# A change to a kernel

A Trainium2 kernel in Tile for eight cores. Each change is traced through the code before it is run; then its result is given, and at the end why.

## The inputs

From the reference program:

~~~python
kernel_name = 'mk_decoder_postln_d1_seqx_r4_0f1b91'
~~~

The reference program's inputs, by name, type and shape, before any split over the cores:

~~~text
x: bfloat16 [16, 256, 512]
ctx_2048: bfloat16 [16, 256, 512]
L0_attn_Wq: bfloat16 [512, 2048]
L0_attn_bq: bfloat16 [2048]
L0_attn_Wk: bfloat16 [512, 512]
L0_attn_bk: bfloat16 [512]
L0_attn_Wv: bfloat16 [512, 512]
L0_attn_bv: bfloat16 [512]
L0_attn_Wo: bfloat16 [2048, 512]
L0_attn_bo: bfloat16 [512]
L0_xattn_w: bfloat16 [512]
L0_xattn_u: bfloat16 [512]
L0_ffn_W: bfloat16 [512, 512]
L0_ffn_bias: bfloat16 [512]
L0_ffn_rw1: bfloat16 [64, 512]
L0_ffn_rb1: bfloat16 [64]
L0_ffn_rw2: bfloat16 [32, 64]
L0_ffn_rb2: bfloat16 [32]
L0_ffn_A: bfloat16 [16, 16, 512]
L0_ffn_B: bfloat16 [16, 512, 16]
L0_ffn_gates: bfloat16 [16]
~~~

## The kernel

This version passes the check below.

~~~python
import numpy as np
import ml_dtypes
import concourse.bass as bass
from concourse import mybir
from concourse.kernels.custom_comms.mesh import tile_mesh_allgather_device
BF = mybir.dt.bfloat16
F = mybir.dt.float32
U32 = mybir.dt.uint32
A = mybir.ActivationFunctionType
OP = mybir.AluOpType
RG = [list(range(8))]
SH = ("core_a", "core_b", "hbm")
H, HKV, D, G = 16, 4, 128, 4
SCALE = 0.25
EPS = 1e-5
def input_shard_spec():
    return {"x": (SH, None, None), "ctx_2048": (SH, None, None)}
def _consts():
    d = np.arange(128)
    eye = np.eye(128)
    rot = np.zeros((128, 128))
    rot[d[0::2], d[1::2]] = -1.0
    rot[d[1::2], d[0::2]] = 1.0
    theta = 1.0 / 10000.0 ** (np.arange(0, 128, 2, dtype=np.float64) / 128)
    ang = np.arange(256)[None, :] * np.repeat(theta, 2)[:, None]
    e0 = np.zeros((128, 128))
    e0[0, :] = 1.0
    iota = np.broadcast_to(np.repeat(np.arange(16), 16)[None, :], (128, 256))
    return np.concatenate([eye, rot, rot.T, e0, np.cos(ang), np.sin(ang), iota], axis=1).astype(ml_dtypes.bfloat16)
def kernel(tc, ins, outs):
    nc = tc.nc
    V, S, T, P, SY = nc.vector, nc.scalar, nc.tensor, nc.gpsimd, nc.sync
    with tc.sbuf_pool(name="cst", bufs=1) as cs, tc.sbuf_pool(name="wk", bufs=2) as wk, \
            tc.sbuf_pool(name="act", bufs=3) as ac, \
            tc.psum_pool(name="mm", bufs=4) as pm, tc.psum_pool(name="po", bufs=1) as po, \
            tc.psum_pool(name="tp", bufs=2) as tpp:
        S.preload_act_table_set("natural_log_exp_and_others")
        cst = cs.tile([128, 1280], BF, name="cst")
        xT = cs.tile([128, 4, 512], BF, tag="sC", name="xT")
        SY.dma_start_transpose(out=xT[:], in_=ins["x"][:].flatten_outer_dims())
        wk_s = cs.tile([128, 4, 512], BF, tag="sA", name="wk_s")
        SY.dma_start(out=wk_s[:], in_=ins["L0_attn_Wk"][:].rearrange("(n p) c -> p n c", p=128))
        SY.dma_start(out=cst[:], in_=nc.inline_tensor(_consts(), name="tables")[:])
        vec = cs.tile([32, 128], BF, name="vec")
        V.memset(vec[:], 0.0)
        S.dma_start(out=vec[0:16, :], in_=ins["L0_attn_bq"][:].rearrange("(h d) -> h d", d=128))
        S.dma_start(out=vec[16:20, :], in_=ins["L0_attn_bk"][:].rearrange("(h d) -> h d", d=128))
        S.dma_start(out=vec[20:24, :], in_=ins["L0_xattn_w"][:].rearrange("(h d) -> h d", d=128))
        S.dma_start(out=vec[24:28, :], in_=ins["L0_xattn_u"][:].rearrange("(h d) -> h d", d=128))
        S.dma_start(out=vec[28:29, 0:64], in_=ins["L0_ffn_rb1"][:].unsqueeze(0))
        wv_s = cs.tile([128, 4, 512], BF, tag="sB", name="wv_s")
        SY.dma_start(out=wv_s[:], in_=ins["L0_attn_Wv"][:].rearrange("(n p) c -> p n c", p=128))
        rowb = cs.tile([128, 3, 512], BF, name="rowb")
        V.memset(rowb[:], 0.0)
        for i, n in enumerate(("L0_attn_bv", "L0_attn_bo", "L0_ffn_bias")):
            S.dma_start(out=rowb[0:1, i, :], in_=ins[n][:].unsqueeze(0))
        wq_s = cs.tile([128, 4, 4, 512], BF, tag="bA", name="wq_s")
        for g in range(4):
            SY.dma_start(out=wq_s[:, g], in_=ins["L0_attn_Wq"][:, g * 512:(g + 1) * 512].rearrange("(n p) c -> p n c", p=128))
        xn = cs.tile([128, 4, 512], BF, name="xn")
        SY.dma_start(out=xn[:], in_=ins["x"][:].flatten_outer_dims().rearrange("(n p) c -> p n c", p=128))
        wo_s = cs.tile([128, 16, 512], BF, tag="bB", name="wo_s")
        for q in range(2):
            SY.dma_start(out=wo_s[:, q * 8:(q + 1) * 8, :], in_=ins["L0_attn_Wo"][q * 1024:(q + 1) * 1024, :].rearrange("(n p) c -> p n c", p=128))
        vT = cs.tile([128, 4, 512], BF, name="vT")
        SY.dma_start_transpose(out=vT[:], in_=ins["ctx_2048"][:].flatten_outer_dims())
        wT = cs.tile([128, 4, 512], BF, name="wT")
        SY.dma_start_transpose(out=wT[:], in_=ins["L0_ffn_W"][:])
        aT = cs.tile([128, 4, 256], BF, name="aT")
        SY.dma_start_transpose(out=aT[:], in_=ins["L0_ffn_A"][:].flatten_outer_dims())
        r1T = cs.tile([128, 4, 64], BF, name="r1T")
        SY.dma_start_transpose(out=r1T[:], in_=ins["L0_ffn_rw1"][:])
        bsb = cs.tile([128, 16, 4, 16], BF, name="bsb")
        SY.dma_start(out=bsb[:], in_=ins["L0_ffn_B"][:].rearrange("e (p j) r -> p e j r", j=4))
        rw2 = cs.tile([32, 64], BF, name="rw2")
        SY.dma_start(out=rw2[:], in_=ins["L0_ffn_rw2"][:])
        rg = cs.tile([128, 2, 16], BF, name="rg")
        SY.dma_start(out=rg[64:65, 0, :], in_=ins["L0_ffn_rb2"][0:16].unsqueeze(0))
        SY.dma_start(out=rg[64:65, 1, :], in_=ins["L0_ffn_gates"][:].unsqueeze(0))
        eye, rot, rotT, e0 = (cst[:, i * 128:(i + 1) * 128] for i in range(4))
        cosb = cst[:, 512:768].unsqueeze(1).to_broadcast([128, 2, 256])
        sinb = cst[:, 768:1024].unsqueeze(1).to_broadcast([128, 2, 256])
        iota = cst[:, 1024:1280]
        def mm(shape=(128, 512), dt=F):
            return pm.tile(list(shape), dt, tag="mm", name="mm")
        epst = cs.tile([128, 1], F, name="epst")
        V.memset(epst[:], EPS)
        vp = tpp.tile([128, 32], BF, tag="tp", name="vp")
        T.transpose(vp[:], vec[:], eye[0:32, 0:32])
        vc = cs.tile([128, 32], F, name="vc")
        V.tensor_copy(out=vc[:], in_=vp[:])
        cn = cs.tile([128, 4], F, name="cn")
        V.tensor_tensor(out=cn[:], in0=vc[:, 20:24], in1=vc[:, 24:28], op=OP.add)
        V.tensor_scalar(out=cn[:], in0=cn[:], scalar1=-1.0, scalar2=None, op0=OP.mult)
        kr = cs.tile([128, 4, 512], BF, name="kr")
        krr = cs.tile([128, 4, 512], BF, name="krr")
        for j in range(4):
            p = mm()
            for c in range(4):
                T.matmul(p[:], lhsT=wk_s[:, c, j * 128:(j + 1) * 128], rhs=xT[:, c, :], start=(c == 0), stop=(c == 3))
            kb = wk.tile([128, 2, 256], BF, tag="kb", name="kb")
            S.activation(out=kb[:], in_=p[:].rearrange("p (b t) -> p b t", b=2), func=A.Identity, bias=vc[:, 16 + j:17 + j])
            kc = wk.tile([128, 2, 256], BF, tag="kc", name="kc")
            ks = wk.tile([128, 2, 256], BF, tag="ks", name="ks")
            V.tensor_tensor(out=kc[:], in0=kb[:], in1=cosb, op=OP.mult)
            V.tensor_tensor(out=ks[:], in0=kb[:], in1=sinb, op=OP.mult)
            p1 = mm()
            T.matmul(p1[:], lhsT=eye, rhs=kc[:].rearrange("p b t -> p (b t)"), start=True, stop=False)
            T.matmul(p1[:], lhsT=rotT, rhs=ks[:].rearrange("p b t -> p (b t)"), start=False, stop=True)
            V.tensor_copy(out=kr[:, j, :], in_=p1[:])
            p2 = mm()
            T.matmul(p2[:], lhsT=rot, rhs=kc[:].rearrange("p b t -> p (b t)"), start=True, stop=False)
            T.matmul(p2[:], lhsT=eye, rhs=ks[:].rearrange("p b t -> p (b t)"), start=False, stop=True)
            S.activation(out=krr[:, j, :], in_=p2[:], func=A.Copy)
        va = cs.tile([128, 4, 4, 130], BF, name="va")
        V.memset(va[:, :, :, 128:130], 1.0)
        for tt in range(4):
            p = mm()
            for c in range(4):
                T.matmul(p[:], lhsT=xT[:, c, tt * 128:(tt + 1) * 128], rhs=wv_s[:, c, :], start=(c == 0), stop=False)
            T.matmul(p[:], lhsT=e0, rhs=rowb[:, 0, :], start=False, stop=True)
            S.activation(out=va[:, tt, :, 0:128], in_=p[:].rearrange("p (j d) -> p j d", j=4), func=A.Copy)
        bp = cs.tile([128, 2, 128, 4], BF, name="bp")
        def prep_ffn():
            for hf in range(2):
                tp = tpp.tile([128, 4, 128], BF, tag="tp", name="tpB")
                for o4 in range(4):
                    src = wk.tile([128, 128], BF, tag="bsrc", name="bsrc")
                    P.tensor_copy(out=src[:].rearrange("p (e r) -> p e r", r=16), in_=bsb[:, hf * 8:(hf + 1) * 8, o4, :])
                    T.transpose(tp[:, o4, :], src[:], eye)
                V.tensor_copy(out=bp[:, hf].rearrange("p a j -> p j a"), in_=tp[:])
            tp = tpp.tile([64, 32], BF, tag="tp", name="tpR")
            T.transpose(tp[:], rw2[:], eye[0:32, 0:32])
            V.memset(r2[64:128, :], 0.0)
            V.tensor_copy(out=r2[0:64, :], in_=tp[:, 0:16])
            V.tensor_tensor(out=r2[64:65, :], in0=rg[64:65, 0, :], in1=rg[64:65, 1, :], op=OP.add)
            for k in range(2):
                V.memset(hs[k][64:128, :], 0.0)
                V.memset(hs[k][64:65, :], 1.0)
        r2 = cs.tile([128, 16], BF, name="r2")
        hs = [cs.tile([128, 128], BF, name=f"hs{k}") for k in range(2)]
        qc = cs.tile([128, 4, 4, 2, 256], BF, name="qc")
        qs = cs.tile([128, 4, 4, 2, 256], BF, name="qs")
        def qproj(j):
            for g in range(4):
                h = g * 4 + j
                p = mm()
                for c in range(4):
                    T.matmul(p[:], lhsT=wq_s[:, g, c, j * 128:(j + 1) * 128], rhs=xT[:, c, :], start=(c == 0), stop=(c == 3))
                qb = ac.tile([128, 2, 256], BF, tag="qb", name="qb")
                S.activation(out=qb[:], in_=p[:].rearrange("p (b t) -> p b t", b=2), func=A.Identity, bias=vc[:, h:h + 1])
                V.tensor_tensor(out=qc[:, j, g], in0=qb[:], in1=cosb, op=OP.mult)
                V.tensor_tensor(out=qs[:, j, g], in0=qb[:], in1=sinb, op=OP.mult)
        on = [cs.tile([128, 4, 4, 128], BF, name=f"on{tt}") for tt in range(4)]
        lsum = cs.tile([128, 4, 16], F, name="lsum")
        def attn(b, j):
            P0 = ac.tile([128, 4, 256], BF, tag="P0", name="P0", bufs=2)
            P1 = ac.tile([128, 4, 128], BF, tag="P1", name="P1", bufs=2)
            for st, gs in ((0, 0), (0, 2), (1, 0)):
                p = mm()
                if st == 0:
                    rc, rs = qc[:, j, gs:gs + 2, b, :], qs[:, j, gs:gs + 2, b, :]
                    dst = P0[:, gs:gs + 2, :]
                    pv = p[:].rearrange("p (g t) -> p g t", g=2)
                else:
                    rc, rs = qc[:, j, :, b, 128:256], qs[:, j, :, b, 128:256]
                    dst = P1[:]
                    pv = p[:].rearrange("p (g t) -> p g t", g=4)
                s0 = b * 256 + st * 128
                T.matmul(pv, lhsT=kr[:, j, s0:s0 + 128], rhs=rc, start=True, stop=False)
                T.matmul(pv, lhsT=krr[:, j, s0:s0 + 128], rhs=rs, start=False, stop=True)
                S.activation(out=dst, in_=pv, func=A.Exp, scale=SCALE)
                if st == 1:
                    P.affine_select(out=P1[:], in_=P1[:], pattern=[[0, 4], [1, 128]], compare_op=OP.is_ge, fill=0.0, base=0, channel_multiplier=-1)
                elif gs == 2:
                    P.affine_select(out=P0[:, :, 0:128], in_=P0[:, :, 0:128], pattern=[[0, 4], [1, 128]], compare_op=OP.is_ge, fill=0.0, base=0, channel_multiplier=-1)
            for th in (1, 0):
                tt = b * 2 + th
                o = po.tile([128, 4, 256], F, tag="o", name="o")
                for g in range(4):
                    if th == 0:
                        T.matmul(o[:, g, 0:129], lhsT=P0[:, g, 0:128], rhs=va[:, b * 2, j, 0:129], start=True, stop=True)
                    else:
                        T.matmul(o[:, g, 0:129], lhsT=P0[:, g, 128:256], rhs=va[:, b * 2, j, 0:129], start=True, stop=False)
                        T.matmul(o[:, g, 0:129], lhsT=P1[:, g, :], rhs=va[:, b * 2 + 1, j, 0:129], start=False, stop=True)
                rl = ac.tile([128, 4], F, tag="rl", name="rl")
                V.reciprocal(rl[:], o[:, :, 128])
                V.tensor_tensor(out=on[tt][:, :, j, :], in0=o[:, :, 0:128], in1=rl[:].unsqueeze(2).to_broadcast([128, 4, 128]), op=OP.mult)
        def ln(ps, out):
            st = wk.tile([128, 6], F, tag="st", name="st")
            mv = wk.tile([128, 2], F, tag="mv", name="mv")
            V.bn_stats(out=st[:], in_=ps)
            V.bn_aggr(out=mv[:], in_=st[:])
            lv = wk.tile([128, 1], F, tag="lv", name="lv")
            S.activation(out=lv[:], in_=mv[:, 1:2], func=A.Ln, bias=epst[:])
            rs = wk.tile([128, 1], F, tag="rs", name="rs")
            S.activation(out=rs[:], in_=lv[:], func=A.Exp, scale=-0.5)
            nm = wk.tile([128, 1], F, tag="nm", name="nm")
            V.scalar_tensor_tensor(out=nm[:], in0=mv[:, 0:1], scalar=-1.0, in1=rs[:], op0=OP.mult, op1=OP.mult)
            S.activation(out=out, in_=ps, func=A.Identity, scale=rs[:], bias=nm[:])
        x1a = cs.tile([128, 4, 512], BF, tag="sA", name="x1a")
        x1 = [x1a[:, tt, :] for tt in range(4)]
        x1Ta = cs.tile([128, 4, 4, 128], BF, tag="sC", name="x1Ta")
        x1T = [x1Ta[:, tt] for tt in range(4)]
        def attn_out(tt):
            oT = wk.tile([128, 16, 128], BF, tag="oT", name="oT")
            for q in range(2):
                tp = tpp.tile([128, 8, 128], BF, tag="tp", name="tpo")
                for i in range(8):
                    h = q * 8 + i
                    T.transpose(tp[:, i, :], on[tt][:, h // 4, h % 4, :], eye)
                if q == 0:
                    V.tensor_copy(out=oT[:, 0:8, :], in_=tp[:])
                else:
                    S.activation(out=oT[:, 8:16, :], in_=tp[:], func=A.Copy)
            p = mm()
            T.matmul(p[:], lhsT=eye, rhs=xn[:, tt, :], start=True, stop=False)
            T.matmul(p[:], lhsT=e0, rhs=rowb[:, 1, :], start=False, stop=False)
            for h in range(16):
                T.matmul(p[:], lhsT=oT[:, h, :], rhs=wo_s[:, h, :], start=False, stop=(h == 15))
            ln(p[:], x1[tt][:])
            tp = tpp.tile([128, 4, 128], BF, tag="tp", name="tpx")
            for c in range(4):
                T.transpose(tp[:, c, :], x1[tt][:, c * 128:(c + 1) * 128], eye)
            V.tensor_copy(out=x1T[tt][:], in_=tp[:])
        prev = {}
        x2a = cs.tile([128, 4, 512], BF, tag="sB", name="x2a")
        x2 = [x2a[:, tt, :] for tt in range(4)]
        x2T = [cs.tile([128, 4, 128], BF, name=f"x2T_{tt}") for tt in range(4)]
        def wkv(tt):
            b, th = tt // 2, tt % 2
            lo = 0
            o_ = wk.tile([128, 4, 129], F, tag="ob", name="ob")
            p_ = wk.tile([128, 4, 129], F, tag="pb", name="pb")
            q_ = wk.tile([128, 4, 129], F, tag="qbs", name="qbs")
            for t_, init, pv in zip((o_, p_, q_), (-1e38, 0.0, 0.0), prev.get(b, (None,) * 3)):
                if th == 0:
                    V.memset(t_[:, :, 0:1], init)
                else:
                    V.tensor_copy(out=t_[:, :, 0:1], in_=pv[:, :, 128:129])
            prev[b] = (o_, p_, q_)
            k = x1T[tt]
            v = vT[:, :, tt * 128:(tt + 1) * 128]
            for c in range(4):
                V.tensor_tensor_scan(out=o_[:, c, lo + 1:lo + 129], data0=k[:, c, :], data1=vc[:, 20 + c:21 + c].to_broadcast([128, 128]),
                                     initial=o_[:, c, lo:lo + 1], op0=OP.max, op1=OP.add)
            dl = wk.tile([128, 4, 128], F, tag="dl", name="dl")
            P.tensor_tensor(out=dl[:], in0=k[:], in1=o_[:, :, lo:lo + 128], op=OP.subtract)
            dx = wk.tile([128, 4, 128], F, tag="dx", name="dx")
            V.tensor_scalar(out=dx[:], in0=dl[:], scalar1=0.0, scalar2=None, op0=OP.max)
            e2 = wk.tile([128, 4, 128], BF, tag="e2", name="e2")
            a2 = dx
            ff = wk.tile([128, 4, 128], F, tag="ff", name="ff")
            S.activation(out=a2[:], in_=dx[:], func=A.Exp, scale=-1.0)
            for c in range(4):
                S.activation(out=ff[:, c, :], in_=dl[:, c, :], func=A.Exp, scale=-1.0, bias=cn[:, c:c + 1])
            V.tensor_scalar(out=dl[:], in0=dl[:], scalar1=0.0, scalar2=None, op0=OP.min)
            S.activation(out=e2[:], in_=dl[:], func=A.Exp)
            ev = wk.tile([128, 4, 128], BF, tag="ev", name="ev")
            V.tensor_tensor(out=ev[:], in0=e2[:], in1=v, op=OP.mult)
            for c in range(4):
                V.tensor_tensor_scan(out=q_[:, c, lo + 1:lo + 129], data0=a2[:, c, :], data1=e2[:, c, :],
                                     initial=q_[:, c, lo:lo + 1], op0=OP.mult, op1=OP.add)
            for c in range(4):
                V.tensor_tensor_scan(out=p_[:, c, lo + 1:lo + 129], data0=a2[:, c, :], data1=ev[:, c, :],
                                     initial=p_[:, c, lo:lo + 1], op0=OP.mult, op1=OP.add)
            t2 = wk.tile([128, 4, 128], F, tag="t2", name="t2")
            V.scalar_tensor_tensor(out=t2[:], in0=ff[:], scalar=1e13, in1=q_[:, :, lo:lo + 128], op0=OP.min, op1=OP.mult)
            lt = wk.tile([128, 4, 128], F, tag="lt", name="lt")
            S.activation(out=lt[:], in_=t2[:], func=A.Ln, bias=1.0)
            rc = lt
            S.activation(out=rc[:], in_=lt[:], func=A.Exp, scale=-1.0)
            t1 = ff
            V.scalar_tensor_tensor(out=t1[:], in0=ff[:], scalar=1e13, in1=p_[:, :, lo:lo + 128], op0=OP.min, op1=OP.mult)
            nu = t1
            P.tensor_tensor(out=nu[:], in0=t1[:], in1=v, op=OP.add)
            y = wk.tile([128, 4, 128], BF, tag="y", name="y")
            V.tensor_tensor(out=y[:], in0=nu[:], in1=rc[:], op=OP.mult)
            p = mm()
            T.matmul(p[:], lhsT=eye, rhs=x1[tt][:], start=True, stop=False)
            for c in range(4):
                T.matmul(p[:, c * 128:(c + 1) * 128], lhsT=y[:, c, :], rhs=eye, start=False, stop=(c == 3))
            ln(p[:], x2[tt][:])
            tp = tpp.tile([128, 4, 128], BF, tag="tp", name="tpy")
            for c in range(4):
                T.transpose(tp[:, c, :], x2[tt][:, c * 128:(c + 1) * 128], eye)
            V.tensor_copy(out=x2T[tt][:], in_=tp[:])
        o_dram = outs[0][:].rearrange("(r b) (h q) c -> b h q r c", b=2, h=2)
        evs = [None]
        def ffn(tt):
            xk = x2T[tt]
            ph = mm((64, 128))
            for c in range(4):
                T.matmul(ph[:], lhsT=r1T[:, c, :], rhs=xk[:, c, :], start=(c == 0), stop=(c == 3))
            pb_ = mm()
            for c in range(4):
                T.matmul(pb_[:], lhsT=xk[:, c, :], rhs=wT[:, c, :], start=(c == 0), stop=False)
            T.matmul(pb_[:], lhsT=eye, rhs=x2[tt][:], start=False, stop=False)
            T.matmul(pb_[:], lhsT=e0, rhs=rowb[:, 2, :], start=False, stop=False)
            pa = mm((128, 2, 128))
            for hf in range(2):
                for c in range(4):
                    T.matmul(pa[:, hf, :], lhsT=aT[:, c, hf * 128:(hf + 1) * 128], rhs=xk[:, c, :], start=(c == 0), stop=(c == 3))
            xa = wk.tile([128, 2, 128], BF, tag="xa", name="xa")
            S.activation(out=xa[:], in_=pa[:], func=A.Copy)
            hb = wk.tile([64, 128], F, tag="hb", name="hb")
            V.tensor_scalar(out=hb[:], in0=ph[:], scalar1=vc[0:64, 28:29], scalar2=None, op0=OP.add)
            hm = wk.tile([64, 128], F, tag="hm", name="hm")
            V.tensor_scalar(out=hm[:], in0=hb[:], scalar1=-40.0, scalar2=None, op0=OP.max)
            S.activation(out=hm[:], in_=hm[:], func=A.Exp, scale=-1.0)
            S.activation(out=hm[:], in_=hm[:], func=A.Ln, bias=1.0)
            S.activation(out=hm[:], in_=hm[:], func=A.Exp, scale=-1.0)
            hv = hs[tt % 2]
            V.tensor_tensor(out=hv[0:64, :], in0=hb[:], in1=hm[:], op=OP.mult)
            pl = mm((128, 16))
            T.matmul(pl[:], lhsT=hv[:], rhs=r2[:], start=True, stop=True)
            lg = wk.tile([128, 16], F, tag="lg", name="lg")
            V.tensor_copy(out=lg[:], in_=pl[:])
            m8 = wk.tile([128, 8], F, tag="m8", name="m8")
            i8 = wk.tile([128, 8], U32, tag="i8", name="i8")
            V.max(out=m8[:], in_=lg[:])
            V.max_index(out=i8[:], in_max=m8[:], in_values=lg[:])
            fi = wk.tile([128, 2], F, tag="fi", name="fi")
            V.tensor_copy(out=fi[:], in_=i8[:, 0:2])
            sw = wk.tile([128, 4], F, tag="sw", name="sw")
            V.tensor_tensor(out=sw[:, 2:3], in0=m8[:, 1:2], in1=m8[:, 0:1], op=OP.subtract)
            S.activation(out=sw[:, 3:4], in_=sw[:, 2:3], func=A.Exp)
            V.tensor_scalar(out=sw[:, 2:3], in0=sw[:, 3:4], scalar1=1.0, scalar2=None, op0=OP.add)
            V.reciprocal(sw[:, 0:1], sw[:, 2:3])
            V.tensor_tensor(out=sw[:, 1:2], in0=sw[:, 0:1], in1=sw[:, 3:4], op=OP.mult)
            c0 = wk.tile([128, 256], BF, tag="c0", name="c0")
            c1 = wk.tile([128, 256], BF, tag="c1", name="c1")
            V.tensor_scalar(out=c0[:], in0=iota, scalar1=fi[:, 0:1], scalar2=sw[:, 0:1], op0=OP.is_equal, op1=OP.mult)
            V.tensor_scalar(out=c1[:], in0=iota, scalar1=fi[:, 1:2], scalar2=sw[:, 1:2], op0=OP.is_equal, op1=OP.mult)
            pc = mm((128, 2, 128))
            for hf in range(2):
                T.matmul(pc[:, hf, :], lhsT=c0[:, hf * 128:(hf + 1) * 128], rhs=eye, start=True, stop=False)
                T.matmul(pc[:, hf, :], lhsT=c1[:, hf * 128:(hf + 1) * 128], rhs=eye, start=False, stop=True)
            wx = wk.tile([128, 2, 128], BF, tag="wx", name="wx")
            V.tensor_tensor(out=wx[:], in0=xa[:], in1=pc[:], op=OP.mult)
            for hf in range(2):
                T.matmul(pb_[:], lhsT=wx[:, hf, :], rhs=bp[:, hf].rearrange("p a j -> p (a j)"), start=False, stop=(hf == 1))
            mine = cs.tile([128, 512], BF, name=f"mine{tt}")
            if tt % 2 == 0:
                evs[0] = cs.tile([128, 2, 8, 512], BF, tag="bA" if tt == 0 else "bB", name=f"every{tt}")
            every = evs[0][:, tt % 2]
            ln(pb_[:], mine[:])
            tile_mesh_allgather_device(tc, every, mine[:], "R p f -> S p R f", replica_groups=RG)
            SY.dma_start(out=o_dram[tt // 2, tt % 2], in_=every)
        for j in range(4):
            qproj(j)
            attn(0, j)
        prep_ffn()
        attn_out(0)
        attn(1, 0)
        attn_out(1)
        wkv(0)
        attn(1, 1)
        attn(1, 2)
        wkv(1)
        attn(1, 3)
        ffn(0)
        attn_out(2)
        ffn(1)
        attn_out(3)
        wkv(2)
        ffn(2)
        wkv(3)
        ffn(3)
~~~

## The check

Each version is built for the chip and then run in the instruction-level simulator with its race detector on. The run must end, and the outputs must be finite and agree with the reference within bounds. A version can fail by a data race, a semaphore race, a deadlock, NaN or inf, wrong values, a read of memory that it has not written, or a refusal by the build. The simulator fills memory that was never written with NaN and refuses most reads of bytes that still belong to an earlier tile. Tile gives a tile its slot at its first write; tiles of one tag take their slots in the order in which the code first writes them, while other ready work may be reordered; a deadlock over slots is found when the kernel is built.

## Change 1, to the kernel above

~~~diff
--- before.py
+++ after.py
@@ -23,45 +23,47 @@
     rot[d[1::2], d[0::2]] = 1.0
     theta = 1.0 / 10000.0 ** (np.arange(0, 128, 2, dtype=np.float64) / 128)
     ang = np.arange(256)[None, :] * np.repeat(theta, 2)[:, None]
+    sgn = np.where(d % 2 == 0, -1.0, 1.0)[:, None]
     e0 = np.zeros((128, 128))
     e0[0, :] = 1.0
     iota = np.broadcast_to(np.repeat(np.arange(16), 16)[None, :], (128, 256))
-    return np.concatenate([eye, rot, rot.T, e0, np.cos(ang), np.sin(ang), iota], axis=1).astype(ml_dtypes.bfloat16)
+    return np.concatenate([eye, rot.T, e0, np.cos(ang), np.sin(ang), sgn * np.sin(ang), iota],
+                          axis=1).astype(ml_dtypes.bfloat16)
 def kernel(tc, ins, outs):
     nc = tc.nc
     V, S, T, P, SY = nc.vector, nc.scalar, nc.tensor, nc.gpsimd, nc.sync
     with tc.sbuf_pool(name="cst", bufs=1) as cs, tc.sbuf_pool(name="wk", bufs=2) as wk, \
             tc.sbuf_pool(name="act", bufs=3) as ac, \
-            tc.psum_pool(name="mm", bufs=4) as pm, tc.psum_pool(name="po", bufs=1) as po, \
+            tc.psum_pool(name="mm", bufs=3) as pm, tc.psum_pool(name="po", bufs=3) as po, \
             tc.psum_pool(name="tp", bufs=2) as tpp:
         S.preload_act_table_set("natural_log_exp_and_others")
-        cst = cs.tile([128, 1280], BF, name="cst")
+        cst = cs.tile([128, 1408], BF, name="cst")
         xT = cs.tile([128, 4, 512], BF, tag="sC", name="xT")
         SY.dma_start_transpose(out=xT[:], in_=ins["x"][:].flatten_outer_dims())
         wk_s = cs.tile([128, 4, 512], BF, tag="sA", name="wk_s")
         SY.dma_start(out=wk_s[:], in_=ins["L0_attn_Wk"][:].rearrange("(n p) c -> p n c", p=128))
-        SY.dma_start(out=cst[:], in_=nc.inline_tensor(_consts(), name="tables")[:])
         vec = cs.tile([32, 128], BF, name="vec")
         V.memset(vec[:], 0.0)
         S.dma_start(out=vec[0:16, :], in_=ins["L0_attn_bq"][:].rearrange("(h d) -> h d", d=128))
         S.dma_start(out=vec[16:20, :], in_=ins["L0_attn_bk"][:].rearrange("(h d) -> h d", d=128))
+        SY.dma_start(out=cst[:], in_=nc.inline_tensor(_consts(), name="tables")[:])
         S.dma_start(out=vec[20:24, :], in_=ins["L0_xattn_w"][:].rearrange("(h d) -> h d", d=128))
         S.dma_start(out=vec[24:28, :], in_=ins["L0_xattn_u"][:].rearrange("(h d) -> h d", d=128))
         S.dma_start(out=vec[28:29, 0:64], in_=ins["L0_ffn_rb1"][:].unsqueeze(0))
         wv_s = cs.tile([128, 4, 512], BF, tag="sB", name="wv_s")
         SY.dma_start(out=wv_s[:], in_=ins["L0_attn_Wv"][:].rearrange("(n p) c -> p n c", p=128))
         rowb = cs.tile([128, 3, 512], BF, name="rowb")
-        V.memset(rowb[:], 0.0)
+        P.memset(rowb[:], 0.0)
         for i, n in enumerate(("L0_attn_bv", "L0_attn_bo", "L0_ffn_bias")):
             S.dma_start(out=rowb[0:1, i, :], in_=ins[n][:].unsqueeze(0))
         wq_s = cs.tile([128, 4, 4, 512], BF, tag="bA", name="wq_s")
         for g in range(4):
             SY.dma_start(out=wq_s[:, g], in_=ins["L0_attn_Wq"][:, g * 512:(g + 1) * 512].rearrange("(n p) c -> p n c", p=128))
-        xn = cs.tile([128, 4, 512], BF, name="xn")
-        SY.dma_start(out=xn[:], in_=ins["x"][:].flatten_outer_dims().rearrange("(n p) c -> p n c", p=128))
         wo_s = cs.tile([128, 16, 512], BF, tag="bB", name="wo_s")
         for q in range(2):
             SY.dma_start(out=wo_s[:, q * 8:(q + 1) * 8, :], in_=ins["L0_attn_Wo"][q * 1024:(q + 1) * 1024, :].rearrange("(n p) c -> p n c", p=128))
+        xn = cs.tile([128, 4, 512], BF, name="xn")
+        SY.dma_start(out=xn[:], in_=ins["x"][:].flatten_outer_dims().rearrange("(n p) c -> p n c", p=128))
         vT = cs.tile([128, 4, 512], BF, name="vT")
         SY.dma_start_transpose(out=vT[:], in_=ins["ctx_2048"][:].flatten_outer_dims())
         wT = cs.tile([128, 4, 512], BF, name="wT")
@@ -77,10 +79,11 @@
         rg = cs.tile([128, 2, 16], BF, name="rg")
         SY.dma_start(out=rg[64:65, 0, :], in_=ins["L0_ffn_rb2"][0:16].unsqueeze(0))
         SY.dma_start(out=rg[64:65, 1, :], in_=ins["L0_ffn_gates"][:].unsqueeze(0))
-        eye, rot, rotT, e0 = (cst[:, i * 128:(i + 1) * 128] for i in range(4))
-        cosb = cst[:, 512:768].unsqueeze(1).to_broadcast([128, 2, 256])
-        sinb = cst[:, 768:1024].unsqueeze(1).to_broadcast([128, 2, 256])
-        iota = cst[:, 1024:1280]
+        eye, rotT, e0 = (cst[:, i * 128:(i + 1) * 128] for i in range(3))
+        cosb, sinb, sgnb = (cst[:, 384 + 256 * i:640 + 256 * i] for i in range(3))
+        iota = cst[:, 1152:1408]
+        def rep(tab, n):
+            return tab.unsqueeze(1).to_broadcast([128, n, 256])
         def mm(shape=(128, 512), dt=F):
             return pm.tile(list(shape), dt, tag="mm", name="mm")
         epst = cs.tile([128, 1], F, name="epst")
@@ -93,34 +96,35 @@
         V.tensor_tensor(out=cn[:], in0=vc[:, 20:24], in1=vc[:, 24:28], op=OP.add)
         V.tensor_scalar(out=cn[:], in0=cn[:], scalar1=-1.0, scalar2=None, op0=OP.mult)
         kr = cs.tile([128, 4, 512], BF, name="kr")
-        krr = cs.tile([128, 4, 512], BF, name="krr")
-        for j in range(4):
+        kcs = {}
+        def kproj(j):
             p = mm()
             for c in range(4):
                 T.matmul(p[:], lhsT=wk_s[:, c, j * 128:(j + 1) * 128], rhs=xT[:, c, :], start=(c == 0), stop=(c == 3))
-            kb = wk.tile([128, 2, 256], BF, tag="kb", name="kb")
+            kb = ac.tile([128, 2, 256], BF, tag="kb", name="kb", bufs=2)
             S.activation(out=kb[:], in_=p[:].rearrange("p (b t) -> p b t", b=2), func=A.Identity, bias=vc[:, 16 + j:17 + j])
-            kc = wk.tile([128, 2, 256], BF, tag="kc", name="kc")
-            ks = wk.tile([128, 2, 256], BF, tag="ks", name="ks")
-            V.tensor_tensor(out=kc[:], in0=kb[:], in1=cosb, op=OP.mult)
-            V.tensor_tensor(out=ks[:], in0=kb[:], in1=sinb, op=OP.mult)
+            kc = ac.tile([128, 2, 256], BF, tag="kc", name="kc", bufs=3)
+            ks = ac.tile([128, 2, 256], BF, tag="ks", name="ks", bufs=3)
+            V.tensor_tensor(out=kc[:], in0=kb[:], in1=rep(cosb, 2), op=OP.mult)
+            V.tensor_tensor(out=ks[:], in0=kb[:], in1=rep(sinb, 2), op=OP.mult)
+            kcs[j] = kc, ks
+        def krope(j):
+            kc, ks = kcs[j]
             p1 = mm()
             T.matmul(p1[:], lhsT=eye, rhs=kc[:].rearrange("p b t -> p (b t)"), start=True, stop=False)
             T.matmul(p1[:], lhsT=rotT, rhs=ks[:].rearrange("p b t -> p (b t)"), start=False, stop=True)
             V.tensor_copy(out=kr[:, j, :], in_=p1[:])
-            p2 = mm()
-            T.matmul(p2[:], lhsT=rot, rhs=kc[:].rearrange("p b t -> p (b t)"), start=True, stop=False)
-            T.matmul(p2[:], lhsT=eye, rhs=ks[:].rearrange("p b t -> p (b t)"), start=False, stop=True)
-            S.activation(out=krr[:, j, :], in_=p2[:], func=A.Copy)
         va = cs.tile([128, 4, 4, 130], BF, name="va")
-        V.memset(va[:, :, :, 128:130], 1.0)
-        for tt in range(4):
+        P.memset(va[:, :, :, 128:130], 1.0)
+        def vproj(tt):
             p = mm()
             for c in range(4):
                 T.matmul(p[:], lhsT=xT[:, c, tt * 128:(tt + 1) * 128], rhs=wv_s[:, c, :], start=(c == 0), stop=False)
             T.matmul(p[:], lhsT=e0, rhs=rowb[:, 0, :], start=False, stop=True)
             S.activation(out=va[:, tt, :, 0:128], in_=p[:].rearrange("p (j d) -> p j d", j=4), func=A.Copy)
         bp = cs.tile([128, 2, 128, 4], BF, name="bp")
+        r2 = cs.tile([128, 16], BF, name="r2")
+        hs = [cs.tile([128, 128], BF, name=f"hs{k}") for k in range(2)]
         def prep_ffn():
             for hf in range(2):
                 tp = tpp.tile([128, 4, 128], BF, tag="tp", name="tpB")
@@ -131,62 +135,61 @@
                 V.tensor_copy(out=bp[:, hf].rearrange("p a j -> p j a"), in_=tp[:])
             tp = tpp.tile([64, 32], BF, tag="tp", name="tpR")
             T.transpose(tp[:], rw2[:], eye[0:32, 0:32])
-            V.memset(r2[64:128, :], 0.0)
+            P.memset(r2[64:128, :], 0.0)
             V.tensor_copy(out=r2[0:64, :], in_=tp[:, 0:16])
             V.tensor_tensor(out=r2[64:65, :], in0=rg[64:65, 0, :], in1=rg[64:65, 1, :], op=OP.add)
             for k in range(2):
-                V.memset(hs[k][64:128, :], 0.0)
-                V.memset(hs[k][64:65, :], 1.0)
-        r2 = cs.tile([128, 16], BF, name="r2")
-        hs = [cs.tile([128, 128], BF, name=f"hs{k}") for k in range(2)]
-        qc = cs.tile([128, 4, 4, 2, 256], BF, name="qc")
-        qs = cs.tile([128, 4, 4, 2, 256], BF, name="qs")
-        def qproj(j):
-            for g in range(4):
-                h = g * 4 + j
-                p = mm()
-                for c in range(4):
-                    T.matmul(p[:], lhsT=wq_s[:, g, c, j * 128:(j + 1) * 128], rhs=xT[:, c, :], start=(c == 0), stop=(c == 3))
-                qb = ac.tile([128, 2, 256], BF, tag="qb", name="qb")
-                S.activation(out=qb[:], in_=p[:].rearrange("p (b t) -> p b t", b=2), func=A.Identity, bias=vc[:, h:h + 1])
-                V.tensor_tensor(out=qc[:, j, g], in0=qb[:], in1=cosb, op=OP.mult)
-                V.tensor_tensor(out=qs[:, j, g], in0=qb[:], in1=sinb, op=OP.mult)
+                P.memset(hs[k][64:128, :], 0.0)
+                P.memset(hs[k][64:65, :], 1.0)
+        qr = [cs.tile([128, 4, 4, 256], BF, name=f"qr{b}") for b in range(2)]
+        def qproj(b, g):
+            qb = ac.tile([128, 4, 256], BF, tag="qb", name="qb")
+            qw = ac.tile([128, 4, 256], BF, tag="qw", name="qw")
+            for jp in range(2):
+                p = mm((128, 2, 256))
+                for jj in range(2):
+                    j = jp * 2 + jj
+                    for c in range(4):
+                        T.matmul(p[:, jj, :], lhsT=wq_s[:, g, c, j * 128:(j + 1) * 128], rhs=xT[:, c, b * 256:(b + 1) * 256],
+                                 start=(c == 0), stop=(c == 3))
+                    S.activation(out=qb[:, j, :], in_=p[:, jj, :], func=A.Identity, bias=vc[:, g * 4 + j:g * 4 + j + 1])
+            S.dma_start(out=qw[0:128:2], in_=qb[1:128:2])
+            S.dma_start(out=qw[1:128:2], in_=qb[0:128:2])
+            V.tensor_tensor(out=qr[b][:, g], in0=qb[:], in1=rep(cosb, 4), op=OP.mult)
+            for jp in range(2):
+                P.tensor_tensor(out=qw[:, jp * 2:jp * 2 + 2], in0=qw[:, jp * 2:jp * 2 + 2], in1=rep(sgnb, 2), op=OP.mult)
+            V.tensor_tensor(out=qr[b][:, g], in0=qr[b][:, g], in1=qw[:], op=OP.add)
         on = [cs.tile([128, 4, 4, 128], BF, name=f"on{tt}") for tt in range(4)]
-        lsum = cs.tile([128, 4, 16], F, name="lsum")
-        def attn(b, j):
+        rl = cs.tile([128, 2, 4, 2, 4], F, name="rl")
+        def attn(b, g):
             P0 = ac.tile([128, 4, 256], BF, tag="P0", name="P0", bufs=2)
             P1 = ac.tile([128, 4, 128], BF, tag="P1", name="P1", bufs=2)
-            for st, gs in ((0, 0), (0, 2), (1, 0)):
-                p = mm()
-                if st == 0:
-                    rc, rs = qc[:, j, gs:gs + 2, b, :], qs[:, j, gs:gs + 2, b, :]
-                    dst = P0[:, gs:gs + 2, :]
-                    pv = p[:].rearrange("p (g t) -> p g t", g=2)
-                else:
-                    rc, rs = qc[:, j, :, b, 128:256], qs[:, j, :, b, 128:256]
-                    dst = P1[:]
-                    pv = p[:].rearrange("p (g t) -> p g t", g=4)
-                s0 = b * 256 + st * 128
-                T.matmul(pv, lhsT=kr[:, j, s0:s0 + 128], rhs=rc, start=True, stop=False)
-                T.matmul(pv, lhsT=krr[:, j, s0:s0 + 128], rhs=rs, start=False, stop=True)
-                S.activation(out=dst, in_=pv, func=A.Exp, scale=SCALE)
-                if st == 1:
-                    P.affine_select(out=P1[:], in_=P1[:], pattern=[[0, 4], [1, 128]], compare_op=OP.is_ge, fill=0.0, base=0, channel_multiplier=-1)
-                elif gs == 2:
-                    P.affine_select(out=P0[:, :, 0:128], in_=P0[:, :, 0:128], pattern=[[0, 4], [1, 128]], compare_op=OP.is_ge, fill=0.0, base=0, channel_multiplier=-1)
-            for th in (1, 0):
-                tt = b * 2 + th
-                o = po.tile([128, 4, 256], F, tag="o", name="o")
-                for g in range(4):
-                    if th == 0:
-                        T.matmul(o[:, g, 0:129], lhsT=P0[:, g, 0:128], rhs=va[:, b * 2, j, 0:129], start=True, stop=True)
-                    else:
-                        T.matmul(o[:, g, 0:129], lhsT=P0[:, g, 128:256], rhs=va[:, b * 2, j, 0:129], start=True, stop=False)
-                        T.matmul(o[:, g, 0:129], lhsT=P1[:, g, :], rhs=va[:, b * 2 + 1, j, 0:129], start=False, stop=True)
-                rl = ac.tile([128, 4], F, tag="rl", name="rl")
-                V.reciprocal(rl[:], o[:, :, 128])
-                V.tensor_tensor(out=on[tt][:, :, j, :], in0=o[:, :, 0:128], in1=rl[:].unsqueeze(2).to_broadcast([128, 4, 128]), op=OP.mult)
-        def ln(ps, out):
+            q = qr[b][:, g]
+            s0 = b * 256
+            for jp in range(2):
+                p = mm((128, 2, 256))
+                for jj in range(2):
+                    T.matmul(p[:, jj], lhsT=kr[:, jp * 2 + jj, s0:s0 + 128], rhs=q[:, jp * 2 + jj, :], start=True, stop=True)
+                S.activation(out=P0[:, jp * 2:jp * 2 + 2, :], in_=p[:], func=A.Exp, scale=SCALE)
+            P.affine_select(out=P0[:, :, 0:128], in_=P0[:, :, 0:128], pattern=[[0, 4], [1, 128]], compare_op=OP.is_ge, fill=0.0, base=0, channel_multiplier=-1)
+            p = mm((128, 4, 128))
+            for j in range(4):
+                T.matmul(p[:, j], lhsT=kr[:, j, s0 + 128:s0 + 256], rhs=q[:, j, 128:256], start=True, stop=True)
+            S.activation(out=P1[:], in_=p[:], func=A.Exp, scale=SCALE)
+            P.affine_select(out=P1[:], in_=P1[:], pattern=[[0, 4], [1, 128]], compare_op=OP.is_ge, fill=0.0, base=0, channel_multiplier=-1)
+            for th in range(2):
+                for jp in range(2):
+                    o = po.tile([128, 2, 256], F, tag="o", name="o")
+                    for jj in range(2):
+                        j = jp * 2 + jj
+                        T.matmul(o[:, jj, 0:129], lhsT=P0[:, j, th * 128:(th + 1) * 128], rhs=va[:, b * 2, j, 0:129], start=True, stop=(th == 0))
+                        if th == 1:
+                            T.matmul(o[:, jj, 0:129], lhsT=P1[:, j, :], rhs=va[:, b * 2 + 1, j, 0:129], start=False, stop=True)
+                    r = rl[:, b, g, th, jp * 2:jp * 2 + 2]
+                    V.reciprocal(r, o[:, :, 128])
+                    V.tensor_tensor(out=on[b * 2 + th][:, g, jp * 2:jp * 2 + 2, :], in0=o[:, :, 0:128],
+                                    in1=r.unsqueeze(2).to_broadcast([128, 2, 128]), op=OP.mult)
+        def ln(ps, out, fast=False):
             st = wk.tile([128, 6], F, tag="st", name="st")
             mv = wk.tile([128, 2], F, tag="mv", name="mv")
             V.bn_stats(out=st[:], in_=ps)
@@ -195,15 +198,21 @@
             S.activation(out=lv[:], in_=mv[:, 1:2], func=A.Ln, bias=epst[:])
             rs = wk.tile([128, 1], F, tag="rs", name="rs")
             S.activation(out=rs[:], in_=lv[:], func=A.Exp, scale=-0.5)
-            nm = wk.tile([128, 1], F, tag="nm", name="nm")
-            V.scalar_tensor_tensor(out=nm[:], in0=mv[:, 0:1], scalar=-1.0, in1=rs[:], op0=OP.mult, op1=OP.mult)
-            S.activation(out=out, in_=ps, func=A.Identity, scale=rs[:], bias=nm[:])
+            if fast:
+                V.tensor_scalar(out=out, in0=ps, scalar1=mv[:, 0:1], scalar2=rs[:], op0=OP.subtract, op1=OP.mult)
+            else:
+                nm = wk.tile([128, 1], F, tag="nm", name="nm")
+                V.scalar_tensor_tensor(out=nm[:], in0=mv[:, 0:1], scalar=-1.0, in1=rs[:], op0=OP.mult, op1=OP.mult)
+                S.activation(out=out, in_=ps, func=A.Identity, scale=rs[:], bias=nm[:])
         x1a = cs.tile([128, 4, 512], BF, tag="sA", name="x1a")
         x1 = [x1a[:, tt, :] for tt in range(4)]
         x1Ta = cs.tile([128, 4, 4, 128], BF, tag="sC", name="x1Ta")
         x1T = [x1Ta[:, tt] for tt in range(4)]
         def attn_out(tt):
             oT = wk.tile([128, 16, 128], BF, tag="oT", name="oT")
+            p = mm()
+            T.matmul(p[:], lhsT=eye, rhs=xn[:, tt, :], start=True, stop=False)
+            T.matmul(p[:], lhsT=e0, rhs=rowb[:, 1, :], start=False, stop=False)
             for q in range(2):
                 tp = tpp.tile([128, 8, 128], BF, tag="tp", name="tpo")
                 for i in range(8):
@@ -213,12 +222,9 @@
                     V.tensor_copy(out=oT[:, 0:8, :], in_=tp[:])
                 else:
                     S.activation(out=oT[:, 8:16, :], in_=tp[:], func=A.Copy)
-            p = mm()
-            T.matmul(p[:], lhsT=eye, rhs=xn[:, tt, :], start=True, stop=False)
-            T.matmul(p[:], lhsT=e0, rhs=rowb[:, 1, :], start=False, stop=False)
             for h in range(16):
                 T.matmul(p[:], lhsT=oT[:, h, :], rhs=wo_s[:, h, :], start=False, stop=(h == 15))
-            ln(p[:], x1[tt][:])
+            ln(p[:], x1[tt][:], fast=(tt == 3))
             tp = tpp.tile([128, 4, 128], BF, tag="tp", name="tpx")
             for c in range(4):
                 T.transpose(tp[:, c, :], x1[tt][:, c * 128:(c + 1) * 128], eye)
@@ -229,58 +235,64 @@
         x2T = [cs.tile([128, 4, 128], BF, name=f"x2T_{tt}") for tt in range(4)]
         def wkv(tt):
             b, th = tt // 2, tt % 2
-            lo = 0
             o_ = wk.tile([128, 4, 129], F, tag="ob", name="ob")
-            p_ = wk.tile([128, 4, 129], F, tag="pb", name="pb")
-            q_ = wk.tile([128, 4, 129], F, tag="qbs", name="qbs")
-            for t_, init, pv in zip((o_, p_, q_), (-1e38, 0.0, 0.0), prev.get(b, (None,) * 3)):
+            p_ = wk.tile([128, 4, 129], BF, tag="pb", name="pb")
+            q_ = wk.tile([128, 4, 129], BF, tag="qbs", name="qbs")
+            a2 = wk.tile([128, 4, 129], F, tag="a2", name="a2")
+            e2 = wk.tile([128, 4, 129], BF, tag="e2", name="e2")
+            ev = wk.tile([128, 4, 129], BF, tag="ev", name="ev")
+            P.memset(a2[:, :, 0:1], 0.0)
+            for t_, init, pv in zip((o_, ev, e2), (-1e38, 0.0, 0.0), prev.get(b, (None,) * 3)):
                 if th == 0:
-                    V.memset(t_[:, :, 0:1], init)
+                    P.memset(t_[:, :, 0:1], init)
                 else:
-                    V.tensor_copy(out=t_[:, :, 0:1], in_=pv[:, :, 128:129])
+                    P.tensor_copy(out=t_[:, :, 0:1], in_=pv[:, :, 128:129])
             prev[b] = (o_, p_, q_)
             k = x1T[tt]
             v = vT[:, :, tt * 128:(tt + 1) * 128]
-            for c in range(4):
-                V.tensor_tensor_scan(out=o_[:, c, lo + 1:lo + 129], data0=k[:, c, :], data1=vc[:, 20 + c:21 + c].to_broadcast([128, 128]),
-                                     initial=o_[:, c, lo:lo + 1], op0=OP.max, op1=OP.add)
             dl = wk.tile([128, 4, 128], F, tag="dl", name="dl")
-            P.tensor_tensor(out=dl[:], in0=k[:], in1=o_[:, :, lo:lo + 128], op=OP.subtract)
-            dx = wk.tile([128, 4, 128], F, tag="dx", name="dx")
-            V.tensor_scalar(out=dx[:], in0=dl[:], scalar1=0.0, scalar2=None, op0=OP.max)
-            e2 = wk.tile([128, 4, 128], BF, tag="e2", name="e2")
-            a2 = dx
-            ff = wk.tile([128, 4, 128], F, tag="ff", name="ff")
-            S.activation(out=a2[:], in_=dx[:], func=A.Exp, scale=-1.0)
-            for c in range(4):
-                S.activation(out=ff[:, c, :], in_=dl[:, c, :], func=A.Exp, scale=-1.0, bias=cn[:, c:c + 1])
-            V.tensor_scalar(out=dl[:], in0=dl[:], scalar1=0.0, scalar2=None, op0=OP.min)
-            S.activation(out=e2[:], in_=dl[:], func=A.Exp)
-            ev = wk.tile([128, 4, 128], BF, tag="ev", name="ev")
-            V.tensor_tensor(out=ev[:], in0=e2[:], in1=v, op=OP.mult)
-            for c in range(4):
-                V.tensor_tensor_scan(out=q_[:, c, lo + 1:lo + 129], data0=a2[:, c, :], data1=e2[:, c, :],
-                                     initial=q_[:, c, lo:lo + 1], op0=OP.mult, op1=OP.add)
-            for c in range(4):
-                V.tensor_tensor_scan(out=p_[:, c, lo + 1:lo + 129], data0=a2[:, c, :], data1=ev[:, c, :],
-                                     initial=p_[:, c, lo:lo + 1], op0=OP.mult, op1=OP.add)
-            t2 = wk.tile([128, 4, 128], F, tag="t2", name="t2")
-            V.scalar_tensor_tensor(out=t2[:], in0=ff[:], scalar=1e13, in1=q_[:, :, lo:lo + 128], op0=OP.min, op1=OP.mult)
+            gg = wk.tile([128, 4, 128], F, tag="gg", name="gg")
+            ff = wk.tile([128, 4, 128], BF, tag="ff", name="ff")
+            t1 = wk.tile([128, 4, 128], BF, tag="t1", name="t1")
+            t2 = wk.tile([128, 4, 128], BF, tag="t2", name="t2")
             lt = wk.tile([128, 4, 128], F, tag="lt", name="lt")
-            S.activation(out=lt[:], in_=t2[:], func=A.Ln, bias=1.0)
-            rc = lt
-            S.activation(out=rc[:], in_=lt[:], func=A.Exp, scale=-1.0)
-            t1 = ff
-            V.scalar_tensor_tensor(out=t1[:], in0=ff[:], scalar=1e13, in1=p_[:, :, lo:lo + 128], op0=OP.min, op1=OP.mult)
-            nu = t1
-            P.tensor_tensor(out=nu[:], in0=t1[:], in1=v, op=OP.add)
+            rc = wk.tile([128, 4, 128], BF, tag="rc", name="rc")
             y = wk.tile([128, 4, 128], BF, tag="y", name="y")
-            V.tensor_tensor(out=y[:], in0=nu[:], in1=rc[:], op=OP.mult)
+            nh = 2
+            w_ = 4 // nh
+            for hh in range(nh):
+                cc = slice(hh * w_, (hh + 1) * w_)
+                for c in range(hh * w_, (hh + 1) * w_):
+                    V.tensor_tensor_scan(out=o_[:, c, 1:129], data0=k[:, c, :], data1=vc[:, 20 + c:21 + c].to_broadcast([128, 128]),
+                                         initial=o_[:, c, 0:1], op0=OP.max, op1=OP.add)
+                V.tensor_tensor(out=dl[:, cc], in0=k[:, cc], in1=o_[:, cc, 0:128], op=OP.subtract)
+                S.activation(out=a2[:, cc, 1:129], in_=dl[:, cc], func=A.Exp, scale=-1.0)
+                V.tensor_scalar(out=gg[:, cc], in0=dl[:, cc], scalar1=0.0, scalar2=None, op0=OP.min)
+                S.activation(out=e2[:, cc, 1:129], in_=gg[:, cc], func=A.Exp)
+                for c in range(hh * w_, (hh + 1) * w_):
+                    S.activation(out=ff[:, c, :], in_=dl[:, c, :], func=A.Exp, scale=-1.0, bias=cn[:, c:c + 1])
+            for hh in range(nh):
+                cc = slice(hh * w_, (hh + 1) * w_)
+                def flat(t_):
+                    return t_[:, cc].rearrange("p c t -> p (c t)")
+                V.tensor_scalar(out=a2[:, cc, 1:129], in0=a2[:, cc, 1:129], scalar1=1.0, scalar2=None, op0=OP.min)
+                V.tensor_tensor_scan(out=flat(q_), data0=flat(a2), data1=flat(e2), initial=0.0, op0=OP.mult, op1=OP.add)
+                V.tensor_scalar(out=ff[:, cc], in0=ff[:, cc], scalar1=1e13, scalar2=None, op0=OP.min)
+                V.tensor_tensor(out=t2[:, cc], in0=ff[:, cc], in1=q_[:, cc, 0:128], op=OP.mult)
+                S.activation(out=lt[:, cc], in_=t2[:, cc], func=A.Ln, bias=1.0)
+                S.activation(out=rc[:, cc], in_=lt[:, cc], func=A.Exp, scale=-1.0)
+                V.tensor_tensor(out=ev[:, cc, 1:129], in0=e2[:, cc, 1:129], in1=v[:, cc], op=OP.mult)
+                V.tensor_tensor_scan(out=flat(p_), data0=flat(a2), data1=flat(ev), initial=0.0, op0=OP.mult, op1=OP.add)
+                V.tensor_tensor(out=t1[:, cc], in0=ff[:, cc], in1=p_[:, cc, 0:128], op=OP.mult)
+                V.tensor_tensor(out=t1[:, cc], in0=t1[:, cc], in1=v[:, cc], op=OP.add)
+            for hh in range(nh):
+                cc = slice(hh * w_, (hh + 1) * w_)
+                V.tensor_tensor(out=y[:, cc], in0=t1[:, cc], in1=rc[:, cc], op=OP.mult)
             p = mm()
             T.matmul(p[:], lhsT=eye, rhs=x1[tt][:], start=True, stop=False)
             for c in range(4):
                 T.matmul(p[:, c * 128:(c + 1) * 128], lhsT=y[:, c, :], rhs=eye, start=False, stop=(c == 3))
-            ln(p[:], x2[tt][:])
+            ln(p[:], x2[tt][:], fast=(tt == 3))
             tp = tpp.tile([128, 4, 128], BF, tag="tp", name="tpy")
             for c in range(4):
                 T.transpose(tp[:, c, :], x2[tt][:, c * 128:(c + 1) * 128], eye)
@@ -292,6 +304,28 @@
             ph = mm((64, 128))
             for c in range(4):
                 T.matmul(ph[:], lhsT=r1T[:, c, :], rhs=xk[:, c, :], start=(c == 0), stop=(c == 3))
+            hb = wk.tile([64, 128], F, tag="hb", name="hb")
+            hm = wk.tile([64, 128], F, tag="hm", name="hm")
+            V.tensor_scalar(out=hm[:], in0=ph[:], scalar1=vc[0:64, 28:29], scalar2=-40.0, op0=OP.add, op1=OP.max)
+            V.tensor_scalar(out=hb[:], in0=ph[:], scalar1=vc[0:64, 28:29], scalar2=None, op0=OP.add)
+            S.activation(out=hm[:], in_=hm[:], func=A.Exp, scale=-1.0)
+            S.activation(out=hm[:], in_=hm[:], func=A.Ln, bias=1.0)
+            S.activation(out=hm[:], in_=hm[:], func=A.Exp, scale=-1.0)
+            hv = hs[tt % 2]
+            V.tensor_tensor(out=hv[0:64, :], in0=hb[:], in1=hm[:], op=OP.mult)
+            pl = mm((128, 16))
+            T.matmul(pl[:], lhsT=hv[:], rhs=r2[:], start=True, stop=True)
+            m8 = wk.tile([128, 8], F, tag="m8", name="m8")
+            i8 = wk.tile([128, 8], U32, tag="i8", name="i8")
+            V.max(out=m8[:], in_=pl[:])
+            sw = wk.tile([128, 4], F, tag="sw", name="sw")
+            S.activation(out=sw[:, 2:3], in_=m8[:, 0:1], func=A.Exp, scale=-1.0, bias=m8[:, 1:2])
+            S.activation(out=sw[:, 3:4], in_=sw[:, 2:3], func=A.Ln, bias=1.0)
+            S.activation(out=sw[:, 0:1], in_=sw[:, 3:4], func=A.Exp, scale=-1.0)
+            V.max_index(out=i8[:], in_max=m8[:], in_values=pl[:])
+            fi = wk.tile([128, 2], F, tag="fi", name="fi")
+            V.tensor_copy(out=fi[:], in_=i8[:, 0:2])
+            V.tensor_tensor(out=sw[:, 1:2], in0=sw[:, 0:1], in1=sw[:, 2:3], op=OP.mult)
             pb_ = mm()
             for c in range(4):
                 T.matmul(pb_[:], lhsT=xk[:, c, :], rhs=wT[:, c, :], start=(c == 0), stop=False)
@@ -303,31 +337,6 @@
                     T.matmul(pa[:, hf, :], lhsT=aT[:, c, hf * 128:(hf + 1) * 128], rhs=xk[:, c, :], start=(c == 0), stop=(c == 3))
             xa = wk.tile([128, 2, 128], BF, tag="xa", name="xa")
             S.activation(out=xa[:], in_=pa[:], func=A.Copy)
-            hb = wk.tile([64, 128], F, tag="hb", name="hb")
-            V.tensor_scalar(out=hb[:], in0=ph[:], scalar1=vc[0:64, 28:29], scalar2=None, op0=OP.add)
-            hm = wk.tile([64, 128], F, tag="hm", name="hm")
-            V.tensor_scalar(out=hm[:], in0=hb[:], scalar1=-40.0, scalar2=None, op0=OP.max)
-            S.activation(out=hm[:], in_=hm[:], func=A.Exp, scale=-1.0)
-            S.activation(out=hm[:], in_=hm[:], func=A.Ln, bias=1.0)
-            S.activation(out=hm[:], in_=hm[:], func=A.Exp, scale=-1.0)
-            hv = hs[tt % 2]
-            V.tensor_tensor(out=hv[0:64, :], in0=hb[:], in1=hm[:], op=OP.mult)
-            pl = mm((128, 16))
-            T.matmul(pl[:], lhsT=hv[:], rhs=r2[:], start=True, stop=True)
-            lg = wk.tile([128, 16], F, tag="lg", name="lg")
-            V.tensor_copy(out=lg[:], in_=pl[:])
-            m8 = wk.tile([128, 8], F, tag="m8", name="m8")
-            i8 = wk.tile([128, 8], U32, tag="i8", name="i8")
-            V.max(out=m8[:], in_=lg[:])
-            V.max_index(out=i8[:], in_max=m8[:], in_values=lg[:])
-            fi = wk.tile([128, 2], F, tag="fi", name="fi")
-            V.tensor_copy(out=fi[:], in_=i8[:, 0:2])
-            sw = wk.tile([128, 4], F, tag="sw", name="sw")
-            V.tensor_tensor(out=sw[:, 2:3], in0=m8[:, 1:2], in1=m8[:, 0:1], op=OP.subtract)
-            S.activation(out=sw[:, 3:4], in_=sw[:, 2:3], func=A.Exp)
-            V.tensor_scalar(out=sw[:, 2:3], in0=sw[:, 3:4], scalar1=1.0, scalar2=None, op0=OP.add)
-            V.reciprocal(sw[:, 0:1], sw[:, 2:3])
-            V.tensor_tensor(out=sw[:, 1:2], in0=sw[:, 0:1], in1=sw[:, 3:4], op=OP.mult)
             c0 = wk.tile([128, 256], BF, tag="c0", name="c0")
             c1 = wk.tile([128, 256], BF, tag="c1", name="c1")
             V.tensor_scalar(out=c0[:], in0=iota, scalar1=fi[:, 0:1], scalar2=sw[:, 0:1], op0=OP.is_equal, op1=OP.mult)
@@ -344,26 +353,44 @@
             if tt % 2 == 0:
                 evs[0] = cs.tile([128, 2, 8, 512], BF, tag="bA" if tt == 0 else "bB", name=f"every{tt}")
             every = evs[0][:, tt % 2]
-            ln(pb_[:], mine[:])
+            ln(pb_[:], mine[:], fast=(tt == 3))
             tile_mesh_allgather_device(tc, every, mine[:], "R p f -> S p R f", replica_groups=RG)
             SY.dma_start(out=o_dram[tt // 2, tt % 2], in_=every)
         for j in range(4):
-            qproj(j)
-            attn(0, j)
+            kproj(j)
+            if j >= 2:
+                krope(j - 2)
+        for tt in range(2):
+            vproj(tt)
+            krope(tt + 2)
+        qproj(0, 0)
+        vproj(2)
+        vproj(3)
+        qproj(0, 1)
+        attn(0, 0)
+        qproj(0, 2)
+        attn(0, 1)
+        qproj(0, 3)
+        attn(0, 2)
+        qproj(1, 0)
+        attn(0, 3)
+        attn_out(0)
+        qproj(1, 1)
+        attn_out(1)
+        attn(1, 0)
+        wkv(0)
+        qproj(1, 2)
+        attn(1, 1)
+        qproj(1, 3)
+        attn(1, 2)
         prep_ffn()
-        attn_out(0)
-        attn(1, 0)
-        attn_out(1)
-        wkv(0)
-        attn(1, 1)
-        attn(1, 2)
         wkv(1)
         attn(1, 3)
+        attn_out(2)
         ffn(0)
-        attn_out(2)
-        ffn(1)
         attn_out(3)
         wkv(2)
+        ffn(1)
+        wkv(3)
         ffn(2)
-        wkv(3)
         ffn(3)
~~~

### Trace

1. Hunks in diff order.
- Consts: `rot` dropped, `sgn * np.sin(ang)` added, `cst` 1408 wide.
- PSUM: `mm` 4 to 3 slots; `po` 1 to 3, each `o` now `[128, 2, 256]`.
- Loads: `cst`, `xn` moved; `rowb`, `va`, `r2`, `hs` memsets go to Pool.
- K: `kproj`/`krope`; `kc`, `ks` in `ac` with 3 slots; `krr` gone.
- Q: `qproj(b, g)` with `qw` filled by two strided DMAs; `qr` replaces `qc`/`qs`.
- `attn(b, g)` runs over j; `rl` becomes one tile.
- `ln` gains `fast`; `attn_out` opens `p` before its transposes.
- `wkv`: bf16 `p_`, `q_`, column 0 as seed, flat scans.
- `ffn`: router moved up, reads `pl` in PSUM.
- Call order: `qproj(1, 1..3)` now follow `attn_out(0)`.

2. Table offsets. Three 128-wide blocks end at 384; cos is 384:640, sin 640:896, signed sin 896:1152, iota 1152:1408. 3·128 + 4·256 = 1408, equal to the tile. No use of the `cst` slice `rot`, or of `krr`, `qc`, `qs` or `lsum`, remains.

3. PSUM space. `mm` takes 3 banks. An `o` is 2·256·4 = 2048 bytes, so `po` takes 3. The largest `tp` is 8·128·2 = 2048 bytes, two slots. The sum is 8 of 8 banks.

4. SBUF growth. Out go `krr` 4096, `qc` and `qs` 32768, and `wk` K tiles 6144. In come `qr` 16384, `ac` K tiles 8192, `qb` growth 3072, `qw` 6144 and `cst` 256. The `wkv` tiles total 19504 bytes per buffer before and about 19520 after. The net is a reduction.

5. Rotation. `qw[0:128:2]` takes `qb[1:128:2]`, so even d holds q[d+1], multiplied by −sin; odd d holds q[d−1], multiplied by +sin. The old `rot` has `rot[even, odd] = -1` and `rot[odd, even] = 1`, and sin is equal within a pair, so `qr` is qc + rot·qs. The old `krr` was rotᵀkc + ks = rotᵀkr, so dotting it with `qs` equals `kr` dotted with rot·qs. The scores agree apart from rounding.
Does a partition step of two break a rule? The Trainium skill confines compute operands to a one-row step in dim 0, and says a DMA takes its partition from dim 0. These are DMAs with the step in dim 0. The two writes cover all 128 partitions before `P.tensor_tensor` reads `qw`.

6. K slots. Order: kproj 0, 1, 2, krope 0, kproj 3, krope 1, then krope 2, 3. kproj 3 is the fourth `kc`; it needs slot 0, whose reader krope 0 precedes it. All `kr[:, j]` precede `attn(0, 0)`.

7. Attention. `q = qr[b][:, g]` is `[128, 4, 256]` over j; head g·4+j keeps kv head j, bias column g·4+j and output `on[...][:, g, j]`. In one bank the j groups run one after another: a second `start=True` clears the written-bits but not the finished columns. For th=1 the `stop=False` matmul is followed at once by its partner. Columns 129:256 of `o` are never read. `va[:, 2:4]` is first needed by batch 1, after `vproj(2)` and `vproj(3)`.

8. Shared tag `sC`, one slot: `xT`, then `x1Ta`. `attn_out(0)` ends with `V.tensor_copy(out=x1T[tt][:], in_=tp[:])`, the first write of `x1Ta`, while `qproj(1, 1)`, `(1, 2)` and `(1, 3)`, later in code, still read `xT`. Is that stale data or a cycle? A tile's release depends on all its accessors, so the copy waits until `qproj(1, 3)` has read `xT`; no overwrite occurs. The question left is whether `qproj(1, 3)` needs anything held behind that copy.

9. Walk of the wait. `tp` order is tpo, tpo, tpx0, tpo, tpo, tpx1. tpx0 holds one slot; the two tpo of `attn_out(1)` pass in turn through the other, since their copies go to `oT`; tpx1 then holds it. The next `tp` tiles are tpy of `wkv(0)` and those of `prep_ffn`, later than `qproj(1, 3)` or not needed by it.
`mm` order after `attn_out(0)`: qproj(1,1) 2, attn_out(1) 1, attn(1,0) 3, wkv(0) 1, qproj(1,2) 2, attn(1,1) 3, qproj(1,3) 2. The first write of wkv(0)'s `p` is `lhsT=eye, rhs=x1[tt][:]`, which needs `x1` only; `x1` is in `sA`, whose `wk_s` is finished. So that tile takes a slot and keeps it, leaving two for the following seven tiles, each released by its own activation. `qb`/`qw` have three slots freed by Vector, Pool and DMA work free of `x1T`; `P0`/`P1`, `po` and `on` are also independent. The chain reaches `qproj(1, 3)`, and `xT` is released. No cycle.

10. Other shared tags. `sB`: `wv_s` ends at `vproj(3)`, before `x2a`. `bA`: `wq_s` ends at `qproj(1, 3)`, before `every0` in `ffn(0)`. `bB`: `wo_s` ends at `attn_out(3)`, before `ffn(2)`. All precede in code.

11. `wkv`. Column 0 of `a2` is 0 and column 0 of `e2` is the seed, so the flat scan gives 0·prev + seed there: 129 steps per c, no leak between c=0 and c=1. `zip((o_, ev, e2), ...)` pairs with `(o_, p_, q_)`: `ev` receives p and `e2` receives q. For th=0, dl[0] is about 1e38, giving a2 = 0, ff = 0, e2 = 1. min(exp(−dl), 1) equals exp(−max(dl, 0)). An overflow of exp(−dl) would be clamped to 1 before the scan, as `ff` is clamped to 1e13 before its product.
Every cell of `a2`, `e2` and `ev` is written before its scan. The bf16 outputs cost about 0.4% each. Whether the builder objects to a bf16 scan output cannot be told from these lines; the Trainium skill does not say.

12. `ffn`. `sw[:, 2]` = exp(m1−m0), `sw[:, 0]` = exp(−ln(1+e)) = 1/(1+e), `sw[:, 1]` = `sw[:, 0]`·e: the old weights. `V.max` and `V.max_index` have one fp32 PSUM input, 16 columns. `mm`: ph, pl, pb_, pa, pc; only `pb_` waits on later ones, with two slots left. Pool memsets touch SBUF only. `fast` computes (ps − mean)·rs with two fp32 scalars.

13. Weighing. No ordering, space or initialization fault was found. The riskiest access is the first write of `x1Ta` over `xT`; it closes through the release on all accessors and the independence of `qproj(1, 3)`. Residual risk is bf16 rounding in `wkv` and an unseen builder check. The forecast is a pass.

Verdict before the run: it passes the check (chance of passing: 75 in 100).

### Result

The version passed the check.

## Why change 1 passed

A near version produced NaN or inf:

~~~text
concourse.bass_interp.WorkerFailure: Worker process crashed during simulation: 1 (exit code 1), 2 (exit code 1), 3 (exit code 1), 4 (exit code 1), 5 (exit code 1), 6 (exit code 1), 7 (exit code 1), 8 (exit code 1)
Worker 1 raised bass_rust.NonfiniteError: dt.float32@dl_790_set:[[512, 128], [1, 256]]_acted has 256 nonfinite elements, 0.78125%
(The other workers' errors are in this exception's `raised`, and on stderr.)
~~~

From that version to this one:

~~~diff
--- before.py
+++ after.py
@@ -252,5 +252,5 @@
             v = vT[:, :, tt * 128:(tt + 1) * 128]
             dl = wk.tile([128, 4, 128], F, tag="dl", name="dl")
-            gg = wk.tile([128, 4, 128], BF, tag="gg", name="gg")
+            gg = wk.tile([128, 4, 128], F, tag="gg", name="gg")
             ff = wk.tile([128, 4, 128], BF, tag="ff", name="ff")
             t1 = wk.tile([128, 4, 128], BF, tag="t1", name="t1")
@@ -268,5 +268,6 @@
                 V.tensor_tensor(out=dl[:, cc], in0=k[:, cc], in1=o_[:, cc, 0:128], op=OP.subtract)
                 S.activation(out=a2[:, cc, 1:129], in_=dl[:, cc], func=A.Exp, scale=-1.0)
-                S.activation(out=gg[:, cc], in_=dl[:, cc], func=A.Exp)
+                V.tensor_scalar(out=gg[:, cc], in0=dl[:, cc], scalar1=0.0, scalar2=None, op0=OP.min)
+                S.activation(out=e2[:, cc, 1:129], in_=gg[:, cc], func=A.Exp)
                 for c in range(hh * w_, (hh + 1) * w_):
                     S.activation(out=ff[:, c, :], in_=dl[:, c, :], func=A.Exp, scale=-1.0, bias=cn[:, c:c + 1])
@@ -276,5 +277,4 @@
                     return t_[:, cc].rearrange("p c t -> p (c t)")
                 V.tensor_scalar(out=a2[:, cc, 1:129], in0=a2[:, cc, 1:129], scalar1=1.0, scalar2=None, op0=OP.min)
-                V.tensor_scalar(out=e2[:, cc, 1:129], in0=gg[:, cc], scalar1=1.0, scalar2=None, op0=OP.min)
                 V.tensor_tensor_scan(out=flat(q_), data0=flat(a2), data1=flat(e2), initial=0.0, op0=OP.mult, op1=OP.add)
                 V.tensor_scalar(out=ff[:, cc], in0=ff[:, cc], scalar1=1e13, scalar2=None, op0=OP.min)
~~~

The version passes. The place most easily broken is the first column of each `th == 0` step in `wkv`. There `P.memset(t_[:, :, 0:1], init)` seeds `o_` with -1e38, so `dl` is about 1e38 at t = 0.

`V.tensor_scalar(out=gg[:, cc], in0=dl[:, cc], scalar1=0.0, scalar2=None, op0=OP.min)` turns that into 0 before `S.activation(out=e2[:, cc, 1:129], in_=gg[:, cc], func=A.Exp)`, which gives 1. The opposite sign in `a2` and `ff` sends 1e38 to 0.

The near version ran `S.activation(out=gg[:, cc], in_=dl[:, cc], func=A.Exp)` first and clamped to 1.0 only on the way into `e2`. The clamp would have made the final value 1, but the run stopped at the activation. Its message counts 256 nonfinite elements, 0.78125%. One half-tile holds 128·2·128 = 32768 elements, and 128 partitions times two c is 256: exactly the t = 0 column. The message names the activated `dl`.

The deciding rule comes from the message: a nonfinite activation result ends the run even if a later line clamps it. The kernel before the change obeyed it too, by overwriting `dl` with its minimum against 0 before forming `e2`.

On a chip. No chip run of this version is shown, and a pass in the simulator leaves that open.

The trace in hindsight. Step 11 met the deciding spot: "dl[0] is about 1e38, giving a2 = 0, ff = 0, e2 = 1" is right, but it did not name the clamp before the exponential as what saves the run. Its closing reason is false: "An overflow of exp(−dl) would be clamped to 1 before the scan". The near version also clamped before the scan, and the activation itself stopped the run. What holds is that no `exp(−dl)` overflowed in the passing run. The counts in steps 3, 4, 6 and 9 recompute correctly. The pass settles, for the build and simulator, the bf16 scan output doubted in step 11 and the `xT`/`x1Ta` wait of steps 8 and 9.

To carry over. When a clamp moves across an exponential, check the exponential's own output at the seeded first column: under this checker a later minimum does not excuse an infinity.
